# A change to a kernel

A Trainium2 kernel in raw Bass. Each change is traced through the code before it is run; then its result is given, and at the end why.

## The inputs

From the reference program:

~~~python
kernel_name = 'mk_adaln_ffn_d1_seqx_r8_fa4d2c'
_drawn_inputs = setup_inputs
def setup_inputs(seed: int=0):
    np.random.seed(seed)
    _w = jnp.asarray
    def _rec_inputs():
        import jax
        import jax.numpy as jnp
        _rk = jax.random.key(seed)
        x = -0.000125 + 0.9999 * jax.random.normal(jax.random.fold_in(_rk, 1), (128, 32, 512), jnp.float32)
        _lenS = 32 - jax.random.randint(jax.random.fold_in(_rk, 7), (128,), 0, max(1, 32 // 4) + 1, jnp.int32)
        _lenS2 = 32 - jax.random.randint(jax.random.fold_in(_rk, 8), (128,), 0, max(1, 32 // 4) + 1, jnp.int32)
        cond_128 = 0.0061147 + 1.02565 * jax.random.normal(jax.random.fold_in(_rk, 11), (128, 128), jnp.float32)
        fside_S_0 = -0.022604 + 0.987366 * jax.random.normal(jax.random.fold_in(_rk, 12), (32,), jnp.float32)
        return (x, cond_128, fside_S_0)
    x, cond_128, fside_S_0 = _rec_inputs()
    def _L0_cond_setup():
        import jax, jax.numpy as jnp
        import numpy as np
        from jax import lax
        N, C_IN, L = (32, 32, 512)
        C_OUT, K, GROUPS = (32, 9, 4)
        C_DIM, PAD, STRIDE = (128, 4, 1)
        key = jax.random.key(seed)
        k1, k2, k3, k4, k5 = jax.random.split(key, 5)
        x = jax.random.normal(k1, (N, C_IN, L), dtype=jnp.float32)
        c = jax.random.normal(k2, (N, C_DIM), dtype=jnp.float32)
        weight = jax.random.normal(k3, (C_OUT, C_IN // GROUPS, K), dtype=jnp.float32)
        c_weight = jax.random.normal(k4, (C_OUT, C_DIM), dtype=jnp.float32)
        bias = jax.random.normal(k5, (C_OUT,), dtype=jnp.float32)
        return {'x': x, 'c': c, 'weight': weight, 'c_weight': c_weight, 'bias': bias}
    _L0_cond_all = _L0_cond_setup()
    _L0_cond_in = {k: v for k, v in _L0_cond_all.items() if k in ('weight', 'c_weight')}
    del _L0_cond_all
    def _L0_ffn_setup():
        import jax, jax.numpy as jnp
        import numpy as np
        D = 512
        F = 1376
        B, S = (4, 256)
        key = jax.random.key(seed)
        k_x, k_g, k_u, k_d = jax.random.split(key, 4)
        scale = 0.02
        return {'x': jax.random.normal(k_x, (B, S, D), dtype=jnp.float32), 'W_gate': jax.random.normal(k_g, (F, D), dtype=jnp.float32) * scale, 'W_up': jax.random.normal(k_u, (F, D), dtype=jnp.float32) * scale, 'W_down': jax.random.normal(k_d, (D, F), dtype=jnp.float32) * scale}
    _L0_ffn_all = _L0_ffn_setup()
    _L0_ffn_in = {k: v for k, v in _L0_ffn_all.items() if k in ('W_gate', 'W_up', 'W_down')}
    del _L0_ffn_all
    return {'x': x, 'cond_128': cond_128, 'fside_S_0': fside_S_0, 'L0_cond_weight': _L0_cond_in['weight'], 'L0_cond_c_weight': _L0_cond_in['c_weight'], 'L0_ffn_W_gate': _L0_ffn_in['W_gate'], 'L0_ffn_W_up': _L0_ffn_in['W_up'], 'L0_ffn_W_down': _L0_ffn_in['W_down']}
def setup_inputs(seed=0):
    import zlib
    import numpy as np
    out = dict(_drawn_inputs(seed))
    spreads = {}
    factors = {}
    for name, (base, spread) in spreads.items():
        noise = np.random.default_rng([zlib.crc32(name.encode()), seed]).standard_normal(out[name].shape)
        drawn = base * np.exp(spread * noise) if base else spread * noise
        out[name] = jnp.asarray(drawn.astype(out[name].dtype))
    for name, factor in factors.items():
        out[name] = (out[name] * factor).astype(out[name].dtype)
    return out
~~~

## The kernel

This version passes the check below. Parts that the changes do not touch are left out, as marked.

~~~python
from contextlib import ExitStack
import concourse.bass as bass
from concourse import mybir
F32 = mybir.dt.float32
F32R = mybir.dt.float32r
BF16 = mybir.dt.bfloat16
ALU = mybir.AluOpType
ACT = mybir.ActivationFunctionType
P = 128
def adaln_ffn(nc, x, cond, bias, conv_w, ctx_w, w_gate, w_up, w_down, out):
    N, CH, L = x.shape
    _, CG, TAPS = conv_w.shape
    F = w_gate.shape[0]
    G = CH // CG
    PAD = TAPS // 2
    R = P // CG
    KC = L // P
    JJ = P // R
    WB = 4
    STEPS = L // R // WB
    TOK = WB * P
    OB = TOK // N
    FC = -(-F // P)
    HEAD_P = R - PAD
    HEAD0 = HEAD_P * CG
    HALO = TAPS - 1
    QN = HALO + R
    TB0 = (R - HALO) * CG
    ROW = L + PAD
    CPG = STEPS + 1
    LD = 16
    assert N == P and CG == 8 and R == 16 and KC == 4 and QN % 2 == 0 and G * CG == conv_w.shape[0]
    assert FC == 11 and STEPS == 8 and G >= 2
# ... lines 34 to 48 left out
    NG = 3
    NNAT = 4
# ... lines 51 to 61 left out
    TOTAL = base(G)
# ... lines 63 to 73 left out
    with ExitStack() as ctx:
        def sb(name, shape, dt=F32, stack=ctx):
            return stack.enter_context(nc.sbuf_tensor(name, shape, dt))
        def sem(name):
            return ctx.enter_context(nc.semaphore(name))
        saved = nc.dram_tensor("saved", [SAVED, P, TOK], F32, kind="Internal").ap()
        turned = nc.dram_tensor("turned", [KC, JJ, R, CG, P], F32, kind="Internal").ap()
        g_all = sb("g_all", [P, FC, 2, TOK])
        hc_hi = sb("hc_hi", [P, KINDS, 2, TOK], F32R)
        hc_lo = sb("hc_lo", [P, KINDS, 2, TOK], F32R)
        ring = sb("ring", [P, NS, TOK], F32R)
        with ExitStack() as early:
# ... lines 86 to 91 stand in the diff
        mix = sb("mix", [P, 6, TOK])
        w_nat = sb("w_nat", [P, NNAT, ROW])
        xt_hi = sb("xt_hi", [P, (2 * WB + 1) * P], F32R)
        xt_lo = sb("xt_lo", [P, (2 * WB + 1) * P], F32R)
        x_in = sb("x_in", [P, CG, P])
        x_blk = sb("x_blk", [P, WB, R, CG])
        win = sb("win", [P, JJ, P])
        head = sb("head", [P, P])
        ctxb = sb("ctxb", [P, G, P])
        toep = sb("toep", [P, G, QN, CG])
        ta_hi = sb("ta_hi", [P, P], F32R)
        ta_lo = sb("ta_lo", [P, P], F32R)
        tb_hi = sb("tb_hi", [P, P], F32R)
        tb_lo = sb("tb_lo", [P, P], F32R)
        ident = sb("ident", [P, P])
        copy0, copy2, copy4, act_a, sig_a, act_b = (mix[:, n, :] for n in range(6))
        def down_nat(f):
            return w_nat[:, (f + 2) % NDOWN, 0:L].rearrange("d (q f) -> d q f", q=KC)
        x_first = g_all[:, 0:KC - 1, :, :].rearrange("p i a t -> p i (a t)").rearrange("p i (c l) -> p i c l", c=CG)
        win_first = g_all[:, 3:3 + KC, :, :].rearrange("p i a t -> p i (a t)").rearrange("p i (w n) -> p i w n", w=JJ)
        s_first = {K_S1: g_all[:, 7, :, :], K_S2: g_all[:, 8, :, :], K_S3: g_all[:, 9, :, :], K_S4: g_all[:, 10, :, :]}
        blk_first = copy0.rearrange("n (b r c) -> n b r c", b=WB, r=R)
        res = g_all[:, 8:10, :, :].rearrange("p a b t -> p (a b) t")
        ctx_w_rep = res[:, 0, :].rearrange("d (g p o) -> d g p o", g=G, p=R)
# ... lines 116 to 118 left out
        conv_w_t = res[0:CG * TAPS, 1, 384:384 + 3 * CH // 2].bitcast(BF16).rearrange("k (a o) -> k a o", a=3)
        conv_w_nat = res[0:CH, 1, 432:432 + CG * TAPS]
        conv_w_rest = res[0:CG * TAPS, 2, 160:160 + 2 * CH].rearrange("k (a o) -> k a o", a=2)
        ones = res[0:1, 2, 256:256 + P]
        bias_row = res[0:1, 2, 384:384 + G * CG]
        bias_rep = res[0:1, 3, :].rearrange("a (g m) -> a g m", g=G)
        SEL_W = QN + R - 1
        select_f32 = res[0:CG * TAPS, 2, 0:CG * SEL_W // 2]
        select = select_f32.bitcast(BF16).rearrange("k (s c) -> k s c", c=CG)
        banks = [ctx.enter_context(nc.psum_tensor(f"bank{n}", [P, TOK], F32)) for n in range(8)]
        chain_ps = (banks[0], banks[1])
        second_ps, third_ps = banks[2], banks[3]
        xt_ps, conv_ps, gate_ps, up_ps = banks[4:8]
# ... lines 132 to 136 left out
        consts = sem("consts")
# ... lines 138 to 142 left out
        toep_mm = sem("toep_mm")
        bias_loaded = sem("bias_loaded")
        ctx_done = sem("ctx_done")
        toep_done = sem("toep_done")
# ... lines 147 to 161 left out
        x_first_loaded = [sem(f"x_first_loaded{i}") for i in range(KC)]
        x_loaded = sem("x_loaded")
        x_blocked = sem("x_blocked")
        x_turned = sem("x_turned")
        xt_hi_done = sem("xt_hi_done")
        xt_lo_done = sem("xt_lo_done")
# ... lines 168 to 172 left out
        staged = [[sem(f"staged{half}_{i}") for i in range(KC)] for half in range(2)]
# ... lines 174 to 187 left out
        g_done = [sem("g_a_done"), sem("g_b_done")]
# ... lines 189 to 192 left out
        y_added = sem("y_added")
        res_loaded = [sem(f"res_loaded{i}") for i in range(2 * OB)]
        y_stored = [sem(f"y_stored{i}") for i in range(2 * OB)]
# ... lines 196 to 200 left out
        def lag(g):
            return 1 if g == 0 else 0
# ... lines 203 to 207 left out
        def spills(grp, i):
            return 2 * (i + 1) if grp == 0 else KC * (grp + 1) + i + 1
        def res_at(tt):
            return g_all[:, tt, 0, :]
        def slot_w(s, part, q, w):
            at = (2 * part + q) * P
            return ring[:, s % NS, at:at + w]
        def up1_w(part, q, w):
            at = (2 * part + q) * P
            return up1[:, at:at + w]
# ... lines 218 to 224 left out
                f, kind = phase1[n]
                return product_done[kind], FC * g + f + 1
            f, late = (n - PRODUCTS) // 2 % FC, (n - PRODUCTS) // (2 * FC)
            half = late if g == 0 else 1
            return down_done, UNITS * g + units(g).index((f, half)) + 1
        def x_place(grp, i):
            return x_first[:, i - 1] if grp == 0 and i > 0 else x_in[:]
        def blocks(grp, k):
            return blk_first if grp == 0 and k % 2 == 1 else x_blk
        def copy_block(copy, grp, k):
# ... lines 235 to 240 stand in the diff
        def xt(grp):
            return xt_first if grp == 0 else (xt_hi[:], xt_lo[:])
        def xt_bank(grp, k):
            return chain_ps[0] if grp == 0 and k % 2 == 1 else xt_ps
        def conv_bank(grp, k):
            return third_ps if grp == 0 and k % 2 == 0 else conv_ps
        def windows(grp, i):
            return win_first[:, i] if grp == 0 else win
        def terms(w_hi, w_lo, v_hi, v_lo):
            return ((w_hi, v_hi), (w_lo, v_hi), (w_hi, v_lo))
        def ahead(g, m):
            steps = (("split", RAW_A1), ("split", RAW_A2), ("split", RAW_B2), ("sum", K_S1), ("split", K_S1), ("sum", K_S3),
                     ("split", K_S3), ("sum", K_S2), ("split", K_S2), ("sum", K_S4), ("split", K_S4))
            n = m - (FC if g == 0 else 3)
            return steps[n] if g + 1 < G and 0 <= n < len(steps) else (None, None)
        block = ctx.enter_context(nc.Block())
# ... lines 257 to 264 stand in the diff
                    if 2 * f + kind >= NNAT:
                        sp.wait_ge((gate_turned, up_turned)[kind], f - NNAT // 2 + 1)
                    sp.dma_start(w_nat[0:w, (2 * f + kind) % NNAT, 0:L], (w_gate, w_up)[kind][f * P:f * P + w, :]
                                 ).then_inc(nat_loaded[(2 * f + kind) % NNAT], LD)
            def load_down(f):
                w = width(f)
                if f >= NDOWN:
                    sp.wait_ge(down_turned, f - NDOWN + 1)
                else:
                    sp.wait_ge((gate_turned, up_turned)[f % 2], FC - 1 + f // 2)
                sp.dma_start(down_nat(f)[:, :, 0:w], w_down[:, f * P:f * P + w].rearrange("(q d) f -> d q f", d=P)
                             ).then_inc(down_loaded[f % NDOWN], LD)
            def save_slot(s):
                sp.dma_start(saved[saved_index(s)], ring[:, s % NS, :].bitcast(F32)).then_inc(slot_stored[s % NS], LD)
            def save_products(f):
                for kind in (0, 1, 6, 3, 2, 4, 5):
                    sp.wait_ge(w_made[kind], f + 1)
                    save_slot(product_at(0, f, kind))
            def save_down(f):
                sp.wait_ge(down_made, f + 1)
                for part in range(2):
                    save_slot(down_at(0, f, 0, part))
            def refill(s):
# ... lines 288 to 291 left out
                sp.wait_ge(used, count)
                if is_made(s):
                    sp.wait_ge(slot_stored[s % NS], LD * made_in_slot(s))
                if group_of(new) < 2:
                    first = saved_index(new)
                    sp.wait_ge(slot_stored[first % NS], LD * made_in_slot(first))
                sp.dma_start(ring[:, new % NS, :].bitcast(F32), saved[saved_index(new)]).then_inc(slot_loaded[new % NS], LD)
            def spill(grp, i, k0=0, k1=2):
                sp.wait_ge(conv_out, CPG * grp + 2 * i + k1 + 1)
                w0, w1 = k0 * WB, k1 * WB
                sp.dma_start(turned[i, w0:w1].rearrange("w r o n -> (r o) w n"), windows(grp, i)[:, w0:w1, :]).then_inc(spilled, LD)
            def fetch(grp, i):
                sp.wait_ge(spilled, LD * spills(grp, i))
                for half in range(2):
                    sp.dma_start(stage[:, half, i, :], turned[i].rearrange("w r o n -> (w r) (o n)")[:, half * TOK:(half + 1) * TOK]
                                 ).then_inc(staged[half][i], LD)
            def load_res(g, tt):
                sp.wait_ge(g_lo_done, UNITS * g + units(g).index((tt, 0)) + 1)
                sp.dma_start(res_at(tt), x[:, g * 2 * OB + tt, :]).then_inc(res_loaded[tt], LD)
            def store_y(g, half):
                for tt in range(half * OB, (half + 1) * OB):
                    sp.wait_ge(y_added, 2 * OB * g + tt + 1)
                    sp.dma_start(out[:, g * 2 * OB + tt, :], res_at(tt)).then_inc(y_stored[tt], LD)
            def stored(g):
                for tt in range(2 * OB):
                    sp.wait_ge(y_stored[tt], LD * (g + 1))
            sp.dma_start(conv_w_nat, conv_w.rearrange("o c k -> o (c k)")).then_inc(small_in, LD)
# ... lines 319 to 324 left out
            for i in range(KC):
# ... lines 326 to 330 left out
            sp.wait_ge(x_blocked, 1)
            sp.wait_ge(x_blocked_first, 1)
            load_x(1, 0)
            save_products(0)
            for g in range(G):
                if g > 0:
                    refill(product_at(g, 0, 0))
                for f in range(FC):
                    if g == 0 and f + 3 < FC:
                        load_nat(f + 3)
                    if g == 0 and f == FC - 2:
                        for early in range(NDOWN):
                            load_down(early)
                    if g == 0 and f + 1 < FC:
                        save_products(f + 1)
                    for fk in phase1[7 * f + 1:7 * f + 8]:
# ... lines 347 to 353 stand in the diff
                            sp.wait_ge(hc_done[kind], hc_count(g, 1, kind))
                    if g + 1 < G and k in (3, 5, 7, 9):
                        fetch(g + 1, (k - 3) // 2)
                    if g + 1 < G and k in (2, 4, 6, 8):
                        spill(g + 1, k // 2 - 1)
# ... lines 359 to 365 stand in the diff
                        load_down(f + NDOWN)
                    if g == 0 and half == 0 and f + 1 < FC:
                        save_down(f + 1)
                    if half == 0 and f < 2 * OB:
                        load_res(g, f)
                    if g == 0 or half == 1:
                        for part in range(2):
                            refill(down_at(g, f, half, part))
                    if g == 0 and m == FC + 3:
                        store_y(g, 0)
# ... lines 376 to 378 left out
            for tt in range(2 * OB):
                sp.wait_ge(y_stored[tt], LD * G)
        @block.gpsimd
        def _(pool):
            pool.memset(ident[:], 0.0).then_inc(consts, 1)
            pool.memset(select_f32, 0.0).then_inc(consts, 1)
            pool.memset(tb_hi[:, 0:TB0].bitcast(F32), 0.0).then_inc(consts, 1)
            pool.memset(tb_lo[:, 0:TB0].bitcast(F32), 0.0).then_inc(consts, 1)
            pool.memset(ones, 1.0).then_inc(consts, 1)
            pool.wait_ge(consts, 5)
            pool.affine_select(out=ident[:], in_=ident[:], compare_op=ALU.not_equal, fill=1.0, base=0,
                               pattern=[[-1, P]], channel_multiplier=1).then_inc(consts, 1)
            sel = select[:, R - 1:R - 1 + TAPS, :]
# ... lines 392 to 404 stand in the diff
                w = width(f)
                for kind in range(2):
                    slot = (2 * f + kind) % NNAT
                    pool.wait_ge(nat_loaded[slot], LD * ((2 * f + kind) // NNAT + 1))
                    pool.tensor_copy(w_nat[0:w, slot, L:ROW], w_nat[0:w, slot, 0:PAD]).then_inc(nat_wrapped, 1)
            def mix_t(f):
                w = width(f)
                if f > 0:
                    pool.wait_ge(w_made[K_S3], f)
                    pool.wait_ge(w_made[RAW_B2], f)
# ... lines 415 to 418 left out
                w = width(f)
                for kind in ((K_S1, K_S2) if f == 0 else ()) + (K_S3, RAW_B2):
                    s = product_at(0, f, kind)
                    pool.wait_ge(w_hi_done, w_hi_count(f, kind))
                    pool.tensor_tensor(slot_half(s, 1, w), t_all[:, T_OF[kind], :, 0:w], slot_half(s, 0, w).bitcast(F32),
                                       ALU.subtract).then_inc(w_made[kind], 1)
            def mix_h_first(q):
                for half in range(2):
                    pool.wait_ge(staged[half][q], LD)
                pool.tensor_tensor(s_first[K_S3][:, q, :], stage[:, 0, q, :], stage[:, 1, q, :], ALU.subtract).then_inc(s_done[K_S3], 1)
# ... lines 429 to 434 stand in the diff
            wrap(0)
            block_x(0, 4)
            block_x(0, 5)
            block_x(0, 6)
            block_x(0, 7)
            wrap(1)
            mix_t(0)
            mix_h_first(0)
            mix_h_first(1)
# ... lines 444 to 458 stand in the diff
                pe.wait_ge(consts, 7)
                pe.wait_ge(small_in, LD)
                pe.transpose(xt_ps[0:CG * TAPS, 0:CH], conv_w_nat, ident[0:CH, 0:CH]).then_inc(setup_t, 1)
                pe.wait_ge(ctx_in, 2 * LD)
                pe.transpose(up_ps[:, 0:CH], ctx_w_nat, ident[0:CH, 0:CH])
                pe.transpose(gate_ps[:, 0:P], cond_nat, ident[:]).then_inc(ctx_mm, 1)
            def ctx_products(groups):
                pe.wait_ge(ctx_w_ready, 1)
                pe.wait_ge(cond_ready, 1)
                pe.wait_ge(consts, 8)
                if groups[0] > 0:
                    pe.wait_ge(ctx_done, 1)
                for g in groups:
                    at = slice(g * P, (g + 1) * P)
                    pe.matmul(up_ps[:, at], ctx_w_rep[:, g, :, :], cond_t, start=True, stop=False)
                    mm = pe.matmul(up_ps[:, at], bias_rep[:, g, :], ones, start=False, stop=True)
                mm.then_inc(ctx_mm, 1)
            def toep_products():
                pe.wait_ge(conv_w_ready, 1)
                for q in range(QN):
                    bank, at = (setup_a, setup_b)[q // (QN // 2)], (q % (QN // 2)) * CH
                    first = QN - 1 - q
                    for n in range(3):
                        mm = pe.matmul(bank[:, at:at + CH], select[:, first:first + R, :], conv_w_t[:, n, :],
# ... lines 483 to 504 stand in the diff
                    pe.wait_ge(g_done[1], 1)
                elif grp > 1:
                    pe.wait_ge(conv_out, CPG * grp)
                for n, (t, v) in enumerate(terms(tb_hi, tb_lo, *xt(grp))):
                    mm = pe.matmul(conv_ps[:, 0:P], t[:], v[:, 0:P], start=n == 0, stop=n == 2)
                mm.then_inc(conv_done, 1)
            def conv_step(grp, k):
                bank = conv_bank(grp, k)
                if grp > 0 or k > 0:
                    pe.wait_ge(conv_out, CPG * grp + k + (grp > 0))
                at = xt_at(grp, k)
                for n, (t, v) in enumerate(terms(ta_hi, ta_lo, *xt(grp))):
                    pe.matmul(bank[:], t[:], v[:, at:at + WB * P], start=n == 0, stop=False)
                cols = (WB if k < STEPS - 1 else WB - 1) * P
                pe.wait_ge(xt_hi_done, STEPS * grp + min(k + 2, STEPS))
                pe.wait_ge(xt_lo_done, STEPS * grp + min(k + 2, STEPS))
                for n, (t, v) in enumerate(terms(tb_hi, tb_lo, *xt(grp))):
                    mm = pe.matmul(bank[:, 0:cols], t[:], v[:, at + P:at + P + cols], start=False, stop=n == 2)
                mm.then_inc(conv_done, 1)
            def turn_gate(f):
# ... lines 525 to 528 left out
                for i in range(KC):
                    mm = pe.transpose(gate_ps[:, i * P:i * P + w], w_nat[0:w, 2 * f % NNAT, PAD + i * P:PAD + (i + 1) * P], ident[0:w, 0:w])
                mm.then_inc(gate_turned, 1)
            def turn_up(f):
# ... lines 533 to 538 left out
                for i in range(KC):
                    mm = pe.transpose(up_ps[:, i * P:i * P + w], w_nat[0:w, (2 * f + 1) % NNAT, PAD + i * P:PAD + (i + 1) * P], ident[0:w, 0:w])
                mm.then_inc(up_turned, 1)
            def down_bank(f):
                return gate_ps if f == 0 else (second_ps, chain_ps[1])[f % 2]
            def turn_down(f):
# ... lines 545 to 548 left out
                elif f == 1:
                    pe.wait_ge(silu_b_done, FC - 1)
                elif f == 2:
# ... lines 552 to 554 left out
                for q in range(KC):
                    mm = pe.transpose(down_bank(f)[0:w, q * P:(q + 1) * P], down_nat(f)[:, q, 0:w], ident[:])
                mm.then_inc(down_turned, 1)
            def product(g, f, kind):
# ... lines 559 to 564 left out
                if kind == 0:
                    if f > 1:
                        pe.wait_ge(silu_b_done, n - 1)
                    elif g > 0:
                        pe.wait_ge(y_added, 2 * OB * (g - 1) + OB + f + 1)
                    elif f == 1:
                        pe.wait_ge(t_lo_done, 1)
                elif kind == 1:
                    if n == 1:
                        pe.wait_ge(silu_a_done, 1)
                    elif f > 0:
                        pe.wait_ge(gate_a_done, n - 1)
                    else:
                        pe.wait_ge(y_added, 2 * OB * (g - 1) + OB + 3)
                elif kind == 2:
                    pe.wait_ge(copied0, n)
                elif kind == 3:
                    if n == 1:
                        pe.wait_ge(g_done[0], 1)
                    elif f > 0:
                        pe.wait_ge(up_a_done, n - 1)
                    else:
                        pe.wait_ge(y_added, 2 * OB * g)
                elif kind == 4:
                    pe.wait_ge(copied2, n)
                elif kind == 5:
# ... lines 591 to 594 left out
                for q in range(2):
                    if f == (1 if g == 0 else 0):
                        pe.wait_ge(hc_done[kind], hc_count(g, q, kind))
                    for t, (wt, hv) in enumerate(terms(slot_w(s, 0, q, w), slot_w(s, 1, q, w), hc_hi[:, kind, q, :], hc_lo[:, kind, q, :])):
                        mm = pe.matmul(bank[0:w, :], wt, hv, start=fresh and q == 0 and t == 0, stop=q == 1 and t == 2,
                                       skip_group_check=not fresh)
                mm.then_inc(product_done[kind], 1)
            def plain(operand, weights, bank, start, done=None):
                w = width(0)
                for q in range(2):
# ... lines 605 to 609 left out
                    for t, (wt, hv) in enumerate(terms(w_hi, w_lo, hc_hi[:, operand, q, :], hc_lo[:, operand, q, :])):
                        mm = pe.matmul(bank[0:w, :], wt, hv, start=start and q == 0 and t == 0, stop=not start and q == 1 and t == 2)
                if done is not None:
                    mm.then_inc(done, 1)
            def first_half():
# ... lines 615 to 621 left out
                plain(RAW_B1, None, conv_ps, True, product_done[4])
            def second_half():
# ... lines 624 to 627 left out
                plain(RAW_B2, K_S4, conv_ps, False, product_done[6])
            def down(g, m):
# ... lines 630 to 638 left out
                if f == 0 and half == 0:
                    if g > 0:
                        pe.wait_ge(y_added, 2 * OB * g)
                    else:
                        pe.wait_ge(t_done[T2], FC)
                    if g + 1 < G:
                        pe.wait_ge(conv_out, CPG * (g + 2))
                        pe.wait_ge(xt_lo_done, STEPS * (g + 2))
                elif f == 0:
                    pe.wait_ge(g_done[0], FC * (g + 1))
# ... lines 649 to 652 left out
                for tt in range(OB):
                    at = slice(tt * P, (tt + 1) * P)
                    hi, lo = g_hi[0:w, u % NG, at], g_lo[0:w, u % NG, at]
                    for t, (gs, wd) in enumerate(((hi, wd_hi), (hi, wd_lo), (lo, wd_hi))):
                        mm = pe.matmul(acc(half, tt)[:], gs, wd, start=f == 0 and t == 0, stop=f == FC - 1 and t == 2)
                    if f == FC - 1 and tt < OB - 1:
                        mm.then_inc(y_done, 1)
                mm.then_inc(down_done, 1)
            setup_transposes()
            toep_products()
            turn_x(0, 0)
            turn_x(0, 1)
            ctx_products((0,))
            conv_head(0)
            turn_x(0, 2)
            for k in range(STEPS):
                conv_step(0, k)
                if k + 3 < STEPS:
                    turn_x(0, k + 3)
                if k == 0:
                    ctx_products(range(1, G))
# ... lines 674 to 680 left out
            second_half()
            product(0, 1, 0)
            turn_gate(2)
            for g in range(G):
                conv = g + 1 < G
                if g > 0:
                    product(g, 0, 0)
                for f in range(1 if g == 0 else 0, FC):
                    k = f - lag(g)
                    product(g, f, 1)
                    if g == 0 and f == 1:
# ... lines 692 to 699 stand in the diff
                    product(g, f, 3)
                    if conv and 1 <= k <= STEPS:
                        conv_step(g + 1, k - 1)
                    product(g, f, 4)
                    if g == 0 and f + 2 < FC:
                        turn_gate(f + 2)
                    if f + 1 < FC:
                        product(g, f + 1, 0)
                    else:
                        if g == 0:
# ... lines 710 to 715 left out
                for m in range(1, UNITS):
                    if g == 0 and m + 1 < FC:
                        turn_down(m + 1)
                    down(g, m)
        @block.scalar
        def _(act):
            def hi(dst, src):
                return act.activation(dst, src, ACT.Copy)
            def split_toep(grp):
                if grp == 0:
# ... lines 726 to 731 stand in the diff
                if grp > 0:
# ... lines 733 to 741 stand in the diff
                    used, count = last_use(s - NS)
                    act.wait_ge(used, count)
                    act.wait_ge(slot_stored[s % NS], LD * made_in_slot(s - NS))
            def w_raw(f, kind, src):
                s = product_at(0, f, kind)
                take_slot(s)
                hi(slot_half(s, 0, width(f)), src).then_inc(w_hi_done, 1)
            def w_mixed(f, kind):
                s = product_at(0, f, kind)
                take_slot(s)
                act.wait_ge(t_done[T_OF[kind]], f + 1)
                hi(slot_half(s, 0, width(f)), t_all[:, T_OF[kind], :, 0:width(f)]).then_inc(w_hi_done, 1)
            def prepare(f, part):
                w = width(f)
                if part == 0:
# ... lines 757 to 760 left out
                    hi(x_gate[:, :, 0:w], gate_ps[:].rearrange("p (i f) -> p i f", i=KC)[:, :, 0:w]).then_inc(gate_kept, 1)
# ... lines 762 to 764 left out
                elif part == 1:
                    act.wait_ge(up_turned, f + 1)
                    if f == 0:
                        hi(up1_half(0, w), up_ps[:].rearrange("p (i f) -> p i f", i=KC)[:, 0:2, 0:w])
                    w_raw(f, K_S4, up_ps[:].rearrange("p (i f) -> p i f", i=KC)[:, 2:4, 0:w])
                elif part == 2:
# ... lines 771 to 775 left out
            def split_down(f):
# ... lines 777 to 781 left out
                hi(ring[0:w, down_at(0, f, 0, 0) % NS, :], bank[0:w, :]).then_inc(down_hi_done, 1)
            def split_h(g, kind, q):
# ... lines 784 to 791 left out
                elif kind >= K_S1:
                    act.wait_ge(conv_done, CPG)
                elif kind == K_S2:
                    act.wait_ge(product_done[4], 1)
                hi(dst, src).then_inc(hc_hi_done[kind], 1)
            def split_b1(q):
                act.wait_ge(staged[1][q], LD)
                hi(hc_hi[:, RAW_B1, q, :], stage[:, 1, q, :]).then_inc(hc_hi_done[RAW_B1], 1)
# ... lines 800 to 805 left out
            def copy_chain(n, f, kind):
                done, to, copied = {0: (product_done[0], copy0, copied0), 2: (product_done[2], copy2, copied2),
# ... lines 808 to 812 left out
                elif kind == 2:
                    act.wait_ge(g_done[0], n)
                else:
                    act.wait_ge(g_done[1], n)
                w = width(f)
                hi(to[0:w], chain_ps[f % 2][0:w, :]).then_inc(copied, 1)
# ... lines 819 to 822 left out
            def sigmoid_b(n, f):
                act.wait_ge(product_done[5], n + 1)
                act.wait_ge(g_done[1], n)
                w = width(f)
                act.activation(act_b[0:w], chain_ps[f % 2][0:w, :], ACT.Sigmoid).then_inc(sig_b_done, 1)
            def split_g(g, m):
                f, half = units(g)[m]
                w, u = width(f), UNITS * g + m
                act.wait_ge(g_done[half], FC * g + f + 1)
# ... lines 832 to 838 left out
                hi(g_hi[0:w, u % NG, :], g_all[0:w, f, half, :]).then_inc(g_hi_done, 1)
# ... lines 840 to 842 left out
            act.wait_ge(consts, 7)
            act.activation(head[0:1, 0:1], ident[0:1, 0:1], ACT.Sigmoid)
            act.wait_ge(ctx_mm, 1)
            hi(cond_t, gate_ps[:, 0:P]).then_inc(cond_ready, 1)
            act.wait_ge(x_first_loaded[0], LD)
            copy_block(hi, 0, 0)
            act.wait_ge(toep_mm, 1)
            hi(toep[:, :, 0:QN // 2, :], setup_a[:, 0:QN // 2 * CH].rearrange("p (q g o) -> p g q o", g=G, o=CG)).then_inc(toep_done, 1)
# ... lines 851 to 853 left out
            def keep_ctx(n, groups):
                act.wait_ge(ctx_mm, n + 1)
                hi(ctxb[:, groups, :], up_ps[:].rearrange("p (g n) -> p g n", g=G)[:, groups, :]).then_inc(ctx_done, 1)
            keep_ctx(1, slice(0, 1))
            for k in range(STEPS):
                if k + 2 < STEPS:
                    split_x(0, k + 2)
                if k == 1:
                    keep_ctx(2, slice(1, G))
# ... lines 863 to 879 left out
            for g in range(G):
                conv = g + 1 < G
                if g > 0:
                    copy_chain(FC * g, 0, 0)
                for f in range(1 if g == 0 else 0, FC):
                    n, k = FC * g + f, f - lag(g)
                    more = g == 0 and f + 1 < FC
                    last = f == FC - 1
                    if more:
                        prepare(f + 1, 0)
                    if conv and k == 0:
                        split_toep(g + 1)
                    if conv and 0 <= k < STEPS:
                        split_x(g + 1, k)
                    if last:
# ... lines 895 to 902 left out
                    if last:
# ... lines 904 to 911 left out
                    if last and g == 0:
# ... lines 913 to 925 left out
        def _(dve):
            def lo(dst, src, hi_part):
                return dve.tensor_tensor(dst, src, hi_part.bitcast(F32), ALU.subtract)
            def copy_ctx_w():
                dve.wait_ge(ctx_mm, 1)
                dve.tensor_copy(ctx_w_rep, up_ps[:, 0:CH].rearrange("d (g a o) -> d g a o", g=G, a=1)
                                .broadcast_to([P, G, R, CG])).then_inc(ctx_w_ready, 1)
            def split_conv_w():
                dve.wait_ge(setup_t, 1)
                for n in range(3):
                    rest = xt_ps[0:CG * TAPS, 0:CH] if n == 0 else conv_w_rest[:, n - 1, :]
                    last = dve.tensor_copy(conv_w_t[:, n, :], rest)
                    if n < 2:
                        last.then_inc(setup_t, 1)
# ... lines 940 to 942 left out
                last.then_inc(conv_w_ready, 1)
            def read_toep():
                dve.wait_ge(toep_mm, 1)
                q0 = QN // 2
                dve.tensor_copy(toep[:, :, q0:QN, :], setup_b[:, 0:q0 * CH].rearrange("p (q g o) -> p g q o", g=G, o=CG)
                                ).then_inc(toep_done, 1)
            def split_toep(grp):
                if grp == 0:
                    dve.wait_ge(toep_done, 2)
                dve.wait_ge(t_hi_done, grp + 1)
                t = [part[:].rearrange("p (q o) -> p q o", o=CG) for part in (ta_lo, ta_hi, tb_lo, tb_hi)]
                if grp == 0:
                    q0 = QN // 2
                    in_bank = [part[:, 0:q0 * CH].rearrange("p (q g o) -> p g q o", g=G, o=CG)[:, grp, :, :] for part in (setup_a, setup_b)]
                    lo(t[0][:, 0:q0 - HALO, :], in_bank[0][:, HALO:q0, :], t[1][:, 0:q0 - HALO, :])
                    lo(t[0][:, q0 - HALO:, :], in_bank[1][:, :, :], t[1][:, q0 - HALO:, :])
                    lo(t[2][:, R - HALO:, :], in_bank[0][:, 0:HALO, :], t[3][:, R - HALO:, :]).then_inc(t_lo_done, 1)
# ... lines 960 to 971 stand in the diff
                dve.wait_ge(w_hi_done, w_hi_count(f, kind))
                lo(slot_half(s, 1, w), src, slot_half(s, 0, w)).then_inc(w_made[kind], 1)
            def prepare(f, part):
                w = width(f)
                up = up_ps[:].rearrange("p (i f) -> p i f", i=KC)
                if part == 0:
                    w_lo(f, RAW_A1, x_gate[:, 0:2, 0:w])
                    w_lo(f, RAW_A2, x_gate[:, 2:4, 0:w])
                elif part == 1:
                    if f == 0:
                        dve.wait_ge(w_hi_done, w_hi_count(f, K_S4))
                        lo(up1_half(1, w), up[:, 0:2, 0:w], up1_half(0, w))
# ... lines 984 to 995 left out
            def split_down(f):
# ... lines 997 to 999 left out
                lo(ring[0:w, down_at(0, f, 0, 1) % NS, :], bank[0:w, :], ring[0:w, down_at(0, f, 0, 0) % NS, :]).then_inc(down_made, 1)
            def read_head(grp):
                dve.wait_ge(ctx_done, 1 if grp == 0 else 2)
                dve.wait_ge(conv_done, CPG * grp + 1)
                dve.tensor_tensor(head[HEAD0:P, :], conv_ps[HEAD0:P, 0:P], ctxb[HEAD0:P, grp, :],
                                  ALU.add).then_inc(conv_out, 1)
            def read_conv(grp, k):
# ... lines 1007 to 1010 left out
                to = windows(grp, i)
                w0, n = (k % 2) * WB, WB if k < STEPS - 1 else WB - 1
                last = dve.tensor_tensor(to[:, w0:w0 + n, :], conv_bank(grp, k)[:, 0:n * P].rearrange("p (w n) -> p w n", w=n),
                                         ctxb[:, grp:grp + 1, :].broadcast_to([P, n, P]), ALU.add)
                if k == STEPS - 1:
                    dve.tensor_tensor(to[0:HEAD0, JJ - 1, :], conv_bank(grp, k)[0:HEAD0, n * P:(n + 1) * P],
                                      ctxb[0:HEAD0, grp, :], ALU.add)
                    dve.wait_ge(conv_out, CPG * grp + 1)
                    last = dve.tensor_copy(to[HEAD0:P, JJ - 1, :], head[HEAD0:P, :])
                last.then_inc(conv_out, 1)
            def mix_h_first(kind, q):
# ... lines 1022 to 1027 left out
                elif kind == K_S2:
# ... lines 1029 to 1035 left out
            def mix_h(g, kind, q):
# ... lines 1037 to 1041 left out
                elif kind == K_S3:
# ... lines 1043 to 1045 left out
                elif kind == K_S2:
# ... lines 1047 to 1053 left out
            def split_h(g, kind, q):
                dve.wait_ge(hc_hi_done[kind], hc_count(g, q, kind))
                lo(hc_lo[:, kind, q, :], hc_source(g, kind)[:, q, :], hc_hi[:, kind, q, :]).then_inc(hc_done[kind], 1)
            def split_b1(q):
                dve.wait_ge(hc_hi_done[RAW_B1], q + 1)
                lo(hc_lo[:, RAW_B1, q, :], stage[:, 1, q, :], hc_hi[:, RAW_B1, q, :]).then_inc(hc_done[RAW_B1], 1)
            def first_gated(half):
                w = width(0)
                bank, up, sig = ((second_ps, third_ps, sig_a), (chain_ps[0], conv_ps, act_b))[half]
# ... lines 1063 to 1067 left out
                dve.tensor_tensor(g_all[0:w, 0, half, :], up[0:w, :], act[0:w], ALU.mult).then_inc(g_done[half], 1)
            def gate_a(n, f):
                dve.wait_ge(product_done[1], n + 1)
                dve.wait_ge(copied0, n)
                dve.wait_ge(g_done[0], n)
# ... lines 1073 to 1090 left out
            def gated(n, f, half):
                w = width(f)
                if half == 0:
                    dve.wait_ge(up_a_done, n)
                    dve.wait_ge(silu_a_done, n + 1)
                    if n >= FC and f < 2 * OB:
                        dve.wait_ge(y_stored[f], LD * (n // FC))
                    dve.tensor_tensor(g_all[0:w, f, 0, :], copy2[0:w], act_a[0:w], ALU.mult).then_inc(g_done[0], 1)
                else:
                    dve.wait_ge(up_b_done, n)
                    dve.wait_ge(silu_b_done, n + 1)
                    dve.tensor_tensor(g_all[0:w, f, 1, :], copy4[0:w], act_b[0:w], ALU.mult).then_inc(g_done[1], 1)
            def split_g(g, m):
# ... lines 1104 to 1106 left out
                lo(g_lo[0:w, u % NG, :], g_all[0:w, f, half, :], g_hi[0:w, u % NG, :]).then_inc(g_lo_done, 1)
            def add_residual(g, half):
                for tt in range(OB):
                    at = half * OB + tt
                    dve.wait_ge(res_loaded[at], LD * (g + 1))
                    if tt < OB - 1:
                        dve.wait_ge(y_done, 2 * (OB - 1) * g + (OB - 1) * half + tt + 1)
                    else:
                        dve.wait_ge(down_done, UNITS * g + units(g).index((FC - 1, half)) + 1)
                    dve.tensor_tensor(res_at(at), acc(half, tt)[:], res_at(at), ALU.add).then_inc(y_added, 1)
# ... lines 1117 to 1123 left out
            for k in range(STEPS):
                if k + 2 < STEPS:
# ... lines 1126 to 1141 left out
            first_gated(0)
            for kind in (K_S2, K_S1):
                split_h(0, kind, 0)
                split_h(0, kind, 1)
            first_gated(1)
            prepare(1, 2)
            split_h(0, K_S3, 0)
            split_h(0, K_S3, 1)
            for g in range(G):
                conv = g + 1 < G
                for f in range(1 if g == 0 else 0, FC):
# ... lines 1153 to 1158 stand in the diff
                    if more:
                        prepare(f + 1, 0)
                    if n == 1:
                        mix_h_first(K_S4, 0)
                        mix_h_first(K_S4, 1)
                    if conv and k == 0:
                        split_toep(g + 1)
                    if conv and 0 <= k < STEPS:
                        split_x(g + 1, k)
                    if last:
                        split_g(g, 0)
# ... lines 1170 to 1175 left out
                    if last:
# ... lines 1177 to 1180 left out
                    if conv and 1 <= k <= STEPS:
                        read_conv(g + 1, k - 1)
                    up_b(n, f)
                    if last and g == 0:
# ... lines 1185 to 1189 left out
                for m in range(2, UNITS):
# ... lines 1191 to 1194 left out
                    for q in range(2):
                        if step == "split":
                            split_h(g + 1, kind, q)
                        elif step == "sum":
# ... lines 1199 to 1219 left out
~~~

## The check

Each version is built for the chip and then run in the instruction-level simulator with its race detector on. The run must end, and the outputs must be finite and agree with the reference within bounds. A version can fail by a data race, a semaphore race, a deadlock, NaN or inf, wrong values, a read of memory that it has not written, or a refusal by the build. The simulator fills memory that was never written with NaN and refuses most reads of bytes that still belong to an earlier tile.

## Change 1, to the kernel above

~~~diff
--- before.py
+++ after.py
@@ -86,6 +86,7 @@
             x_gate = sb("x_gate", [P, KC, P], F32, early)
             t_all = sb("t_all", [P, 4, 2, P], F32, early)
             up1 = sb("up1", [P, TOK], F32R, early)
+            reorder = sb("reorder", [P, P], F32, early)
         g_hi = sb("g_hi", [P, NG, TOK], F32R)
         g_lo = sb("g_lo", [P, NG, TOK], F32R)
         stage = sb("stage", [P, 2, KC, TOK])
@@ -235,6 +236,11 @@
             r0 = (k % 2) * WB * R
             copy(blocks(grp, k)[:, :, :, :], x_place(grp, k // 2)[:, :, r0:r0 + WB * R]
                  .rearrange("n c (b r) -> n b r c", r=R)).then_inc(x_blocked_first if grp == 0 and k == 0 else x_blocked, 1)
+        QUAD = 32
+        NB, CQ = P // QUAD, CG // (P // QUAD)
+        x_turn = x_blk[:, :, :, :].rearrange("n b r c -> n (b r c)")
+        def x_split_from(grp, k):
+            return xt_bank(grp, k)[:] if grp == 0 else x_turn
         def xt_at(grp, k):
             return (k if grp == 0 else k % 2) * WB * P
         xt_first = [part[:, K_S1:, :, :].rearrange("p k q t -> p (k q t)") for part in (hc_hi, hc_lo)]
@@ -257,8 +263,15 @@
         @block.sync
         def _(sp):
             def load_x(grp, i):
+                if grp > 0:
+                    for quad in range(NB):
+                        for c in range(CQ):
+                            sp.dma_start(x_in[quad * QUAD:(quad + 1) * QUAD, c::CQ, :],
+                                         x[:, grp * CG + quad * CQ + c, i * P:(i + 1) * P].rearrange("(b n) l -> n b l", b=NB)
+                                         ).then_inc(x_loaded, LD)
+                    return
                 sp.dma_start(x_place(grp, i), x[:, grp * CG:(grp + 1) * CG, i * P:(i + 1) * P]
-                             ).then_inc(x_first_loaded[i] if grp == 0 else x_loaded, LD)
+                             ).then_inc(x_first_loaded[i], LD)
             def load_nat(f):
                 w = width(f)
                 for kind in range(2):
@@ -347,7 +360,7 @@
                         refill(product_at(g, *fk))
                     k = f - lag(g)
                     if g + 1 < G and k in (0, 2, 4):
-                        sp.wait_ge(x_blocked, STEPS * (g + 1) + k + 1)
+                        sp.wait_ge(x_turned, STEPS * (g + 1) + k + 2)
                         load_x(g + 1, k // 2 + 1)
                     if g + 1 < G and k == 2:
                         for kind in range(KINDS):
@@ -359,7 +372,7 @@
                 if g == 0:
                     save_down(0)
                 if g + 2 < G:
-                    sp.wait_ge(x_blocked, STEPS * (g + 2) - 1)
+                    sp.wait_ge(x_turned, STEPS * (g + 2))
                     load_x(g + 2, 0)
                 for m, (f, half) in enumerate(units(g)):
                     if g == 0 and half == 0 and f + NDOWN < FC:
@@ -392,13 +405,8 @@
             pool.affine_select(out=sel, in_=sel, compare_op=ALU.not_equal, fill=1.0, base=0,
                                pattern=[[-1, TAPS], [-TAPS, CG]], channel_multiplier=1).then_inc(consts, 1)
             def block_x(grp, k):
-                if grp == 0:
-                    pool.wait_ge(x_first_loaded[k // 2], LD)
-                else:
-                    pool.wait_ge(x_loaded, LD * (KC * (grp - 1) + k // 2 + 1))
-                if grp > 0:
-                    pool.wait_ge(x_turned, STEPS * grp + k)
-                elif k > 1:
+                pool.wait_ge(x_first_loaded[k // 2], LD)
+                if k > 1:
                     pool.wait_ge(x_turned, k - 1)
                 copy_block(pool.tensor_copy, grp, k)
             def wrap(f):
@@ -429,6 +437,8 @@
             pool.wait_ge(bias_loaded, LD)
             pool.tensor_copy(bias_rep.rearrange("a g (r o) -> a g r o", r=R),
                              bias_row.rearrange("a (g r o) -> a g r o", g=G, r=1).broadcast_to([1, G, R, CG])).then_inc(consts, 1)
+            turned_rows = ident[:].rearrange("p (r m) -> p m r", r=R)
+            pool.tensor_copy(reorder[:].rearrange("p (m r) -> p m r", r=R), turned_rows).then_inc(consts, 1)
             block_x(0, 1)
             block_x(0, 2)
             block_x(0, 3)
@@ -444,15 +454,11 @@
             mix_t_lo(0)
             for g in range(G):
                 for f in range(FC):
-                    if g + 1 < G and f == 0:
-                        block_x(g + 1, 0)
                     if g == 0 and f + 2 < FC:
                         wrap(f + 2)
                     if g == 0 and f + 1 < FC:
                         mix_t(f + 1)
                         mix_t_lo(f + 1)
-                    if g + 1 < G and lag(g) <= f < STEPS - 1 + lag(g):
-                        block_x(g + 1, f + 1 - lag(g))
         @block.tensor
         def _(pe):
             def setup_transposes():
@@ -483,22 +489,29 @@
                                        start=n == 0, stop=n == 2)
                 mm.then_inc(toep_mm, 1)
             def turn_x(grp, k):
-                if grp == 0 and k == 0:
+                if k == 0:
                     pe.wait_ge(x_blocked_first, 1)
-                else:
-                    pe.wait_ge(x_blocked, STEPS * grp + k)
-                if grp == 0 and k == 0:
                     pe.wait_ge(conv_w_ready, 1)
-                elif grp == 0 and k > 1:
+                else:
+                    pe.wait_ge(x_blocked, k)
+                if k > 1:
                     pe.wait_ge(xt_lo_done, k - 1)
-                elif grp > 0:
-                    pe.wait_ge(xt_lo_done, STEPS * grp + k)
-                if k == 0 and grp >= 2:
-                    pe.wait_ge(y_added, 2 * OB * (grp - 1))
                 for b in range(WB):
                     mm = pe.transpose(xt_bank(grp, k)[:, b * P:(b + 1) * P], blocks(grp, k)[:, b, :, :], ident[:])
                 mm.then_inc(x_turned, 1)
+            def reorder_toep():
+                pe.wait_ge(toep_done, 2)
+                pe.wait_ge(consts, 9)
+                pe.wait_ge(xt_lo_done, STEPS)
+                pe.wait_ge(g_done[1], 1)
+                for grp in range(1, G):
+                    to = conv_ps if grp == G - 1 else xt_ps
+                    at = (grp - 1) % 2 * QN * CG
+                    mm = pe.matmul(to[:, at:at + QN * CG], reorder[:], toep[:, grp, :, :], start=True, stop=True)
+                mm.then_inc(toep_mm, 1)
             def conv_head(grp):
+                if grp > 1:
+                    pe.wait_ge(y_added, 2 * OB * (grp - 1))
                 pe.wait_ge(t_lo_done, grp + 1)
                 pe.wait_ge(xt_lo_done, STEPS * grp + 1)
                 if grp == 1:
@@ -692,8 +705,8 @@
                         turn_up(2)
                     if conv and k == 1:
                         conv_head(g + 1)
-                    if conv and 0 <= k < STEPS:
-                        turn_x(g + 1, k)
+                    if g == 0 and k == 0:
+                        reorder_toep()
                     if g == 0 and f == FC - 1:
                         turn_down(0)
                     product(g, f, 2)
@@ -726,6 +739,11 @@
                     act.wait_ge(toep_done, 2)
                 else:
                     act.wait_ge(conv_done, CPG * grp)
+                if grp == 1:
+                    act.wait_ge(toep_mm, 2)
+                    hi(toep[:, 1:G - 1, :, :], xt_ps[:, 0:(G - 2) * QN * CG].rearrange("p (g q o) -> p g q o", g=G - 2, o=CG))
+                    hi(toep[:, G - 1, :, :], conv_ps[:, 0:QN * CG].rearrange("p (q o) -> p q o", o=CG)).then_inc(toep_done, 1)
+                    act.wait_ge(toep_done, 3)
                 hi(ta_hi[:], toep[:, grp:grp + 1, HALO:QN, :])
                 hi(tb_hi[:, TB0:P], toep[:, grp:grp + 1, 0:HALO, :]).then_inc(t_hi_done, 1)
             def split_x(grp, k):
@@ -733,9 +751,9 @@
                     act.wait_ge(conv_done, CPG * grp + (k if k >= 2 else 0))
                 act.wait_ge(x_turned, STEPS * grp + k + 1)
                 at = xt_at(grp, k)
-                last = hi(xt(grp)[0][:, at:at + WB * P], xt_bank(grp, k)[:])
+                last = hi(xt(grp)[0][:, at:at + WB * P], x_split_from(grp, k))
                 if grp > 0 and k % 2 == 0 and k > 0:
-                    last = hi(xt_hi[:, 2 * WB * P:], xt_bank(grp, k)[:, 0:P])
+                    last = hi(xt_hi[:, 2 * WB * P:], x_turn[:, 0:P])
                 last.then_inc(xt_hi_done, 1)
             def take_slot(s):
                 if s >= NS:
@@ -960,12 +978,20 @@
                 else:
                     lo(t[0], toep[:, grp, HALO:QN, :], t[1])
                     lo(t[2][:, R - HALO:, :], toep[:, grp, 0:HALO, :], t[3][:, R - HALO:, :]).then_inc(t_lo_done, 1)
+            def turn_x(grp, k):
+                dve.wait_ge(x_loaded, LD * CG * (KC * (grp - 1) + k // 2 + 1))
+                if grp == 1 and k == 0:
+                    dve.wait_ge(x_turned, STEPS)
+                else:
+                    dve.wait_ge(xt_lo_done, STEPS * grp + k)
+                l0 = k % 2 * WB * R
+                dve.transpose(x_turn, x_in[:, :, l0:l0 + WB * R].rearrange("p m (w r) -> p w m r", r=R)).then_inc(x_turned, 1)
             def split_x(grp, k):
                 dve.wait_ge(xt_hi_done, STEPS * grp + k + 1)
                 at = xt_at(grp, k)
-                last = lo(xt(grp)[1][:, at:at + WB * P], xt_bank(grp, k)[:], xt(grp)[0][:, at:at + WB * P])
+                last = lo(xt(grp)[1][:, at:at + WB * P], x_split_from(grp, k), xt(grp)[0][:, at:at + WB * P])
                 if grp > 0 and k % 2 == 0 and k > 0:
-                    last = lo(xt_lo[:, 2 * WB * P:], xt_bank(grp, k)[:, 0:P], xt_hi[:, 2 * WB * P:])
+                    last = lo(xt_lo[:, 2 * WB * P:], x_turn[:, 0:P], xt_hi[:, 2 * WB * P:])
                 last.then_inc(xt_lo_done, 1)
             def w_lo(f, kind, src):
                 s, w = product_at(0, f, kind), width(f)
@@ -1153,6 +1179,8 @@
                     n, k = FC * g + f, f - lag(g)
                     more = g == 0 and f + 1 < FC
                     last = f == FC - 1
+                    if conv and 0 <= k < STEPS:
+                        turn_x(g + 1, k)
                     gate_a(n, f)
                     if conv and k == 1:
                         read_head(g + 1)
~~~

### Trace

1. Hunks in order.
- `reorder` [P,P] F32 joins the `early` stack.
- `x_turn` becomes a flat view of `x_blk`, and `x_split_from` selects it for groups above 0.
- `load_x` for grp>0 issues 8 DMAs on `x_loaded`.
- SP waits move from `x_blocked` to `x_turned`.
- Pool's `block_x` keeps group 0 only.
- Pool writes `reorder` from `ident` (9th `consts`).
- PE `turn_x` keeps group 0 only. `reorder_toep` writes `xt_ps` and `conv_ps` and makes `toep_mm` 2.
- `conv_head` gains a `y_added` wait.
- ACT rewrites `toep[:, 1:]`, bringing `toep_done` to 3.
- ACT and DVE `split_x` read `x_turn`, and DVE gains `turn_x`.

2. Is `reorder` overlaid too early? `early` holds x_gate 2048 B, t_all 4096, up1 2048 and reorder 512, so reorder sits at 8192..8704 of that region. Afterwards g_hi takes 0..6144 and g_lo 6144..12288. The overlap is therefore with g_lo slot 1, written by `split_g` in the first down phase. DVE's `split_toep(1)` waits `t_hi_done` 2, ACT reaches that after `toep_mm` 2, and PE has read `reorder` by then. The peak does not grow past g_lo.

3. Is the DVE transpose layout right? The DMA gives x_in[32q+n, 2b+c, l] = x[32b+n, 8grp+2q+c, 128i+l]. The 8 writes cover every quadrant, slot and column. The input order (w, m, r) makes each 32-column block one (w, b) with columns 16c+r. The Vector page of the Trainium skill gives 32×32 blocks. Output partition is 32q+16c+r and column is 128w+32b+n. The columns match the old w*128+n, while the rows run channel-major as 16·ch+r.

4. Do the Toeplitz rows follow? reorder[p, 16m+r] = ident[p, 8r+m], so the product's row 16m+r is toep row 8r+m. Only contraction rows are permuted, so head and output rows are untouched. With CH=32, G=4 and QN=24, each group takes 192 columns: groups 1 and 2 sit at 0 and 192 of `xt_ps`, group 3 at 0 of `conv_ps`. ACT reads 384 and 192 columns. The second `start=True` in `xt_ps` clears bits, not data, and nothing accumulates there. The values agree.

5. Are those banks free? `reorder_toep` waits `xt_lo_done` 8, the last group 0 split, and `g_done[1]` 1, after `first_gated(1)` read `conv_ps`. The old kernel wrote `xt_ps` at this point and `conv_ps` one trip later. `conv_head(1)` waits `t_lo_done` 2, which follows ACT's bank reads. For later groups the removed `turn_x` wait on `y_added` reappears in `conv_head`.

6. Does `toep` race? PE waits `toep_done` 2 before reading. ACT writes after `toep_mm` 2, then executes `act.wait_ge(toep_done, 3)` before reading its own output. DVE reads after `t_hi_done`. `toep_mm` goes 1, 2 on PE only, and `toep_done` reaches 3 only after both earlier increments were needed.

7. x buffers. `turn_x(1,0)` waits `x_turned` 8, PE's last read of `x_blk`. Middle trip grp 2, k 3: `x_loaded` 128·(4+1+1)=768 and `xt_lo_done` 19. Last trip grp 3, k 7: 128·12=1536 and 31. ACT's read precedes `xt_hi_done`, which DVE's `split_x` waits for, so the write over `x_turn` is covered on both readers. A batch shares `x_loaded`, yet 128 needs all eight DMAs, and the next batch waits until both halves are turned.

8. Can SP deadlock? At g=0, k=0 it waits `x_turned` 10, given at the start of DVE's k=1 trip. Before that SP has gone through `save_products(f+1)`, `load_nat(f+3)` and the `refill` calls through index 7f+7. DVE trip k=0 needs `split_toep(1)`, hence ACT, hence PE's `reorder_toep`, whose waits all lie before the loop. `load_x(g+1,1)` is then issued before `turn_x(g+1,2)` needs it. Values k=2 and k=4 behave alike with 12 and 14. No cycle appears.

9. Operands. `dve.transpose` takes a [P,512] output and a [P,4,8,16] input, 512 elements each, with three free dims. Whether the builder demands equal shapes, the Trainium skill does not say. The fp32 matmul has 192 columns in one bank, and Pool touches SBUF only.

10. Pool's new copy. Who orders its read of `ident`? The writer is `affine_select(out=ident[:], ...)`, sixth increment of `consts`, on Pool itself. Pool's only `consts` wait is `pool.wait_ge(consts, 5)`, before that writer. Then come the `sel` select, `pool.wait_ge(bias_loaded, LD)`, the bias copy and the new `pool.tensor_copy(reorder..., turned_rows)`. Nothing waits for `consts` 6 or more.

11. Could a path through other engines supply it? `bias_loaded` comes from a DMA whose issue lines are left out; `bias_row` shares no bytes with `ident` or `select`, so the printed code needs no such dependency. PE's `pe.wait_ge(consts, 9)` orders PE after the copy, not the copy after the select. The GPSIMD page of the Trainium skill says completion does not hold back the next Pool instruction, and makes stale bytes a matter of partitions another core wrote; here each core reads its own partitions, so the value is likely right on silicon.

12. Does that close it for a race detector? The kernel orders same-engine pairs by semaphore elsewhere: memsets before the selects by `consts` 5, `mix_t` after Pool's own `w_made[K_S3]`, ACT's new `toep_done` 3, DVE's `xt_lo_done`. `ident` to `reorder` is the one printed read of an own result with no wait and no path. The intervening Pool instructions give distance, not a completion signal.

13. Weighing: layout, counts, banks and liveness hold. The strongest suspicion is the unordered read of `ident` by the `reorder` copy, met early on every schedule if same-engine pairs are checked. The next risk is the transpose's shape rule. If neither is enforced, the version passes with finite, correct values. The forecast leans to a reported data race.

Verdict before the run: it fails with a data race (chance of passing: 45 in 100).

### Result

The version failed with a data race.

~~~text
RaceCondition: Single-core race (core 0)
READ(ident) without proper synchronization with prior op WRITE(ident) which is Pool instruction #11, but this READ is only synchronized with Pool instructions through #9.
Prior Instruction I-1443 :  PL TensorScalarAffineSelect out=[dt.float32@ident_set:[[128, 128], [1, 128]]] in=[R[Pool_val_1065353216_1444], dt.float32@ident_set:[[128, 128], [1, 128]]] base=0 pattern=[[-1, 128]] channel_multiplier=1 compare_op=AluOpType.not_equal fill_value=nan  update:S[consts]++1
Current Instruction I-1451 :  PL TensorCopy out=[dt.float32@reorder_set:[[128, 128], [1, 128]]] in=[dt.float32@ident_set:[[128, 128], [1, 8], [8, 16]]]  update:S[consts]++1
~~~

## Trying a fix

Steps 10 to 12 found this fault. The message's prior write, Pool instruction #11, is the `affine_select` into `ident`; the reader is the `reorder` copy, synchronized only through #9. A wait for `consts` 8, all earlier increments, belongs directly before that copy.

~~~diff
--- before.py
+++ after.py
@@ -438,4 +438,5 @@
             pool.tensor_copy(bias_rep.rearrange("a g (r o) -> a g r o", r=R),
                              bias_row.rearrange("a (g r o) -> a g r o", g=G, r=1).broadcast_to([1, G, R, CG])).then_inc(consts, 1)
+            pool.wait_ge(consts, 8)
             turned_rows = ident[:].rearrange("p (r m) -> p m r", r=R)
             pool.tensor_copy(reorder[:].rearrange("p (m r) -> p m r", r=R), turned_rows).then_inc(consts, 1)
~~~

Five memsets, two selects and the bias copy make `consts` 8, so the wait includes the write of `ident`; the ninth increment comes after it. All eight increments precede the wait on Pool, so no cycle or space is added. The early stop may hide a later fault: the transpose's semantics, the reuse of `xt_ps` and `conv_ps`, or a left-out reader. The printed waits cover those uses, so passing is more likely. Chance of passing: 75 in 100.

The patched version passed the check.

The run confirms the forecast: the wait for `consts` 8 cures the fault and keeps all of the change, though the patched version was not run on a chip. The count goes past the select of `ident` to the `sel` select and the bias copy as well, so the `reorder` copy gives up any overlap with those two. The copy and its wait could also stand after `block_x(0, 7)`.

## Why change 1 failed

The rule that decides the case comes from the message: Pool program order does not stand for completion, so for the check a Pool read of what Pool wrote needs an explicit drain on Pool between the two or a wait, on Pool or through another engine, that covers the writer. Before the change no printed Pool line read `ident` after its select, and PE and ACT read it behind waits for `consts` 7.

On a chip, likely only the checker objects. Both instructions start at partition 0 and span 128, so each Q7 core reads what it wrote itself, and the GPSIMD page's stale-read hazard concerns partitions a different core wrote. Not run on a chip.

The trace in hindsight. Steps 10 to 12 decided it. Step 7 is false in one detail: `x_turned` 8 marks PE's turn for k 7, which reads `blk_first`, since `blocks` gives `x_blk` to even k only. PE's last read of `x_blk` is for k 6, at `x_turned` 7, so the wait for 8 still covers it. Step 8 rested partly on left-out lines, since the body of `refill` that picks `used, count` is not printed. Step 9 left open whether `dve.transpose` accepts differently shaped operands. The patched version keeps that call, so the build accepts it and the check finds its values right. That version also settles, for the check, the layout, bank and liveness questions of steps 2 to 8.

To carry over. When a Pool instruction is added that reads what an earlier Pool instruction wrote, count the semaphore increments up to that writer and find a wait, on Pool or through another engine, that reaches the count before the read, or an explicit drain on Pool between the two. Here a wait for 5 covered the memsets but not the select at 6.
